# A change to a kernel

A Trainium2 kernel in raw Bass. Each change is traced through the code before it is run; then its result is given, and at the end why.

## The inputs

From the reference program:

~~~python
kernel_name = 'mk_decoder_preln_d1_seqx_r8_6cd3f8'
~~~

The reference program's inputs, by name, type and shape:

~~~text
x: float32 [8, 128, 256]
ctx_2048: float32 [8, 128, 256]
L0_attn_Wq: float32 [256, 256]
L0_attn_bq: float32 [256]
L0_attn_Wk: float32 [256, 64]
L0_attn_bk: float32 [64]
L0_attn_Wv: float32 [256, 64]
L0_attn_bv: float32 [64]
L0_attn_Wo: float32 [256, 256]
L0_attn_bo: float32 [256]
L0_ffn_gate_w: float32 [16, 256]
L0_ffn_sgate_w: float32 [1, 256]
L0_ffn_w13: float32 [16, 352, 256]
L0_ffn_w2: float32 [16, 256, 176]
L0_ffn_shared_gate_up_w: float32 [1408, 256]
L0_ffn_shared_down_w: float32 [256, 704]
~~~

## The kernel

This version passes the check below. Parts that the changes do not touch are left out, as marked.

~~~python
from contextlib import ExitStack
import numpy as np
import concourse.bass as bass
from concourse import mybir
F32 = mybir.dt.float32
F32R = mybir.dt.float32r
BF16 = mybir.dt.bfloat16
U32 = mybir.dt.uint32
U16 = mybir.dt.uint16
I32 = mybir.dt.int32
ALU = mybir.AluOpType
ACT = mybir.ActivationFunctionType
AX = mybir.AxisListType
B, T, D = 8, 128, 256
NH, DH, NG = 16, 16, 4
PAD = 32
BLK = 4
TILES = 4
STK = 64
# ... lines 20 to 23 left out
NE, HE, HS = 16, 176, 704
SC = -(-HS // 128)
# ... lines 26 to 44 left out
SCALE = DH ** -0.5
EPS = 1e-5
# ... lines 47 to 53 stand in the diff
        def sb(name, shape, dt=F32):
            return ctx.enter_context(nc.sbuf_tensor(name, shape, dt))
        def bank(name, dt=F32):
            return ctx.enter_context(nc.psum_tensor(name, [128, 2048 // mybir.dt.size(dt)], dt))
        def sem(name):
            return ctx.enter_context(nc.semaphore(name))
        base = -(-nc.sbuf_base // 32) * 32
        cursor = [base]
        def place(name, shape, dt=F32):
            n = 1
            for extent in shape[1:]:
                n *= extent
            at = cursor[0]
            cursor[0] = at + -(-n * mybir.dt.size(dt) // 32) * 32
            return nc.alloc_sbuf_tensor_at(name, shape, dt, offset=at)
        ident = place("ident", [128, 128])
# ... lines 70 to 92 left out
        neg_max = place("neg_max", [128, TILES, BLK])
# ... lines 94 to 114 left out
        after = place("after", [NE, NBLK])
# ... lines 116 to 166 left out
        cursor[0] = max(cursor[0], after_self)
        cross_at = cursor[0]
# ... lines 169 to 176 stand in the diff
        probs = place("probs", [128, TILES, BLK, 128])
        probs_t = place("probs_t", [128, TILES, BLK, 128])
        values_tc = place("values_tc", [128, BLK, 128])
# ... lines 180 to 194 left out
        ps_s = [pb[g][:, :] for g in range(TILES)]
        ps_x, ps_q, ps_o, ps_w = pb[4], pb[5], pb[6], pb[7]
# ... lines 197 to 209 left out
        x_rest = sem("x_rest")
# ... lines 211 to 218 left out
        pads_ready = sem("pads_ready")
# ... lines 220 to 224 left out
        rstd1_ready = sem("rstd1_ready")
# ... lines 226 to 239 left out
        qt_ready = sem("qt_ready")
        kt_ready = sem("kt_ready")
        scores_psum = [sem("scores_psum_s"), sem("scores_psum_c")]
        max_ready = [sem("max_ready_s"), sem("max_ready_c")]
        probs_ready = [sem("probs_ready_s"), sem("probs_ready_c")]
        probs_t_psum = [sem("probs_t_psum_s"), sem("probs_t_psum_c")]
        probs_t_ready = [[sem("probs_t_ready_s0"), sem("probs_t_ready_s1")],
# ... lines 247 to 251 left out
        attn_ready = [sem("attn_ready_s"), sem("attn_ready_c")]
        attn_t_psum = sem("attn_t_psum")
        attn_t_ready = sem("attn_t_ready")
# ... lines 255 to 259 left out
        rstd_ready = [sem("rstd_ready_s"), sem("rstd_ready_c")]
        xn2_ready = sem("xn2_ready")
# ... lines 262 to 271 stand in the diff
        x3_ready = sem("x3_ready")
        xn3_ready = sem("xn3_ready")
# ... lines 274 to 285 left out
        scattered = sem("scattered")
# ... lines 287 to 324 left out
        SELF, CROSS = 0, 1
        @block.sync
        def _(sp):
            sp.dma_start(x[:, 0:2, 0:D], x_in[0:2].rearrange("b p d -> p b d")).then_inc(x_first, 16)
            sp.dma_start(wqkv[:, :, :], wqkv_in.rearrange("(k p) n -> p k n", p=128)).then_inc(wqkv_loaded, 16)
            sp.dma_start(rope[:, :, :], rope_in).then_inc(rope_loaded, 16)
            sp.dma_start(x[:, 2:B, 0:D], x_in[2:B].rearrange("b p d -> p b d")).then_inc(x_rest, 16)
            sp.dma_start(ctx_sb[:, :, :], ctx_in.rearrange("b p d -> p b d")).then_inc(ctx_loaded, 16)
            sp.dma_start(gate[:, :, :], gate_in.rearrange("(k p) n -> p k n", p=128)).then_inc(gate_loaded, 16)
            sp.dma_start(iota[:, :], iota_in.partition_broadcast(128)).then_inc(gate_loaded, 16)
            sp.dma_start(tri[:, :, :].bitcast(U16), tri_in).then_inc(gate_loaded, 16)
            sp.dma_start(upto[:, :], upto_in).then_inc(gate_loaded, 16)
            sp.dma_start(x[:, 0:B, D + TOPK:XW], picks_in).then_inc(gate_loaded, 16)
            sp.dma_start(dump[:, :], dump_in).then_inc(gate_loaded, 16)
            sp.dma_start(sw_raw[:, :], shared_in[0]).then_inc(sw_loaded, 16)
# ... lines 340 to 345 stand in the diff
                sp.dma_start(sw_raw[:, :], shared_in[c]).then_inc(sw_loaded, 16)
                if c == 1:
                    sp.dma_start(x_slots[EMPTY:EMPTY + 128, :], zero_b[:, :].bitcast(F32)).then_inc(rows_zeroed, 16)
                for e in range(NZERO * (c - 1), NZERO * c):
                    if e < NE:
# ... lines 351 to 356 stand in the diff
            def load_rows(n):
                if n >= RB:
                    sp.wait_ge(xbt_psum, n - RB + 1)
                    sp.wait_ge(ids_ready, n - RB + 1)
                row = sp.value_load(table[0:1, NBLK + n:NBLK + n + 1], min_val=0, max_val=EMPTY)
                sp.dma_start(xb[:, n % RB, :], x_slots[bass.ds(row, 128), :]).then_inc(xb_loaded[n % RB], 16)
            def load_down(n):
                if n >= RB:
                    sp.wait_ge(yb_psum, n - RB + 1)
                e = sp.value_load(table[0:1, n:n + 1], min_val=0, max_val=NE - 1)
                sp.dma_start(w2[:, n % RB, :, :].rearrange("p k d -> p (k d)"),
                             w2_in[bass.ds(e, 1)].rearrange("e p k d -> p (e k d)")).then_inc(w2_loaded[n % RB], 16)
            sp.wait_ge(x3_ready, B)
            sp.wait_ge(table_ready, 3)
            for n in range(RB - 1):
                load_down(n)
            sp.wait_ge(scattered, 16 * TOPK * B)
# ... lines 374 to 390 left out
        def _(pool):
# ... lines 392 to 394 left out
            pool.memset(k_stk[:, :, :].bitcast(F32), 0.0).then_inc(pads_ready, 1)
            pool.memset(v_pad[:, :, :], 1.0).then_inc(pads_ready, 1)
            pool.wait_ge(pads_ready, 4)
            pool.wait_ge(var1_ready, 1)
            pool.tensor_tensor(rstd1[:, 0:2], ve1[:, 0:2], expo[:, 0:2], ALU.pow).then_inc(rstd1_ready, 1)
            pool.wait_ge(ident_loaded, 16)
            pool.tensor_copy(ident_b[:, :], ident[:, :]).then_inc(ident_b_ready, 1)
            def turn(f):
# ... lines 403 to 410 left out
                if not isinstance(f, int) or f:
                    pool.wait_ge(qk_low, 2 * f)
                pool.tensor_tensor(qk[:, :], turned[:, :], swapped[:, :], ALU.add).then_inc(qk_ready, 1)
# ... lines 414 to 420 stand in the diff
            pool.wait_ge(wo_loaded, 32)
            for b in range(B):
# ... lines 423 to 429 stand in the diff
                                   ).then_inc(rstd_ready[kind], 1)
            def pad_context(c):
                if not isinstance(c, int) or c:
                    pool.wait_ge(values_psum[CROSS], 2 * c)
# ... lines 434 to 453 stand in the diff
                pool.wait_ge(swh_ready, c + 1)
                pool.tensor_tensor(sw_l[:, bass.ds(c, 1), :].rearrange("p c n -> p (c n)"), sw_raw[:, :],
                                   sw_h[:, bass.ds(c, 1), :].rearrange("p c n -> p (c n)").bitcast(F32), ALU.subtract
                                   ).then_inc(swl_ready, 1)
            def keep_rows(b):
                pool.wait_ge(xn3_ready, b + 1)
                pool.tensor_copy(x[:, bass.ds(b, 1), 0:D].rearrange("p b d -> p (b d)"), xn3[:, :]).then_inc(xn3_kept, 1)
            def scatter(b):
                for k in range(TOPK):
# ... lines 463 to 497 stand in the diff
            keep_rows(B - 2)
            scatter(3)
            split_shared(SC - 1)
            pool.wait_ge(xn3_kept, B - 1)
            pool.wait_ge(slots_ready, 2)
            scatter(4)
            inverse_deviation(CROSS, B - 1)
            keep_rows(B - 1)
            scatter(5)
            scatter(6)
# ... lines 508 to 518 left out
        def _(act):
            act.dma_start(ident[:, :], ident_in).then_inc(ident_loaded, 16)
            act.dma_start(bqkv[:, :], bqkv_in.partition_broadcast(128)).then_inc(rope_loaded, 16)
            act.dma_start(masks[:, :, :].bitcast(U16), masks_in).then_inc(masks_loaded, 16)
            act.dma_start(bo[:, :], bo_in.partition_broadcast(128)).then_inc(wo_loaded, 16)
            act.dma_start(wo[:, :, :], wo_in.rearrange("(k p) n -> p k n", p=128)).then_inc(wo_loaded, 16)
            def front_a(f):
                act.wait_ge(xt1_psum, f + 1)
                act.activation(xt1[:, :, :], ps_w[:, 0:KC * 128].rearrange("p (k n) -> p k n", k=KC), ACT.Copy
                               ).then_inc(xt1_ready, 1)
            def front_c(f, u):
                act.wait_ge(q_psum, 2 * f + u + 1)
                act.activation(qt[:, u, :, :], ps_q[:, :].rearrange("p (j n) -> p j n", j=BLK), ACT.Copy, scale=SCALE
                               ).then_inc(qt_ready, 1)
            def cross_q(c, u):
# ... lines 534 to 550 stand in the diff
                               ).then_inc(probs_t_ready[kind][g // 2], 1)
            def take_values(kind, b):
                act.wait_ge(values_psum[kind], 2 * b + 2)
                act.activation((values_t if kind == SELF else values_tc)[:, :, :],
                               ps_o[:, :].rearrange("p (j n) -> p j n", j=BLK), ACT.Copy).then_inc(values_taken[kind], 1)
            def take_attn_t(b):
                act.wait_ge(attn_t_psum, b + 1)
                act.activation(attn_t[:, :, :], ps_x[:, 0:KC * 128].rearrange("p (k n) -> p k n", k=KC), ACT.Copy
                               ).then_inc(attn_t_ready, 1)
            def take_xth(b, source):
                act.wait_ge(xt3_psum, b + 1)
                act.activation(xth[:, :, bass.ds(b * T, T)],
                               source[:, 0:KC * 128].rearrange("p (k n) -> p k n", k=KC), ACT.Copy
                               ).then_inc(xth_ready, 1)
            def route_exps(i):
                bs = LOTS[i]
                act.wait_ge(shifted_ready, i + 1)
                act.activation(ex[:, bs, :], ex[:, bs, :], ACT.Exp).then_inc(exps_ready, 1)
                act.activation(ex_g[:, bs], logits_of(i)[:, :, NE], ACT.Exp, scale=-1.0).then_inc(exps_ready, 1)
            def iteration(t, cross_on, tail_on, lot=None):
# ... lines 571 to 601 stand in the diff
            front_c(0, 0)
            front_c(0, 1)
# ... lines 604 to 614 left out
            def high_hidden(n):
# ... lines 616 to 618 left out
                act.activation(hid_h[:, n % 2, :], hid[:, n % 2, :], ACT.Copy).then_inc(hidh_ready, 1)
            def take_y(half):
                act.wait_ge(down_done, (half + 1) * SC)
# ... lines 622 to 632 stand in the diff
            gate(0)
# ... lines 634 to 680 left out
        def _(dve):
# ... lines 682 to 688 left out
            def first_norms(bs):
                done = bs.start
                for b in range(bs.start, bs.stop):
                    dve.bn_stats(stat1[:, b, :], x[:, b, 0:D]).then_inc(stats1_ready, 1)
                for b in range(bs.start, bs.stop):
                    dve.wait_ge(stats1_ready, done + b + 1)
                    dve.bn_aggr(mv1[:, b, :], stat1[:, b, :]).then_inc(stats1_ready, 1)
                dve.wait_ge(stats1_ready, 2 * bs.stop)
                dve.tensor_scalar(ve1[:, bs], mv1[:, bs, 1], EPS, None, ALU.add).then_inc(var1_ready, 1)
            def front_n(f):
                if not isinstance(f, int) or f:
                    dve.wait_ge(xt1_psum, f)
                dve.tensor_scalar(xn1[:, :], one(x[:, :, 0:D], f), mv1[:, bass.ds(f, 1), 0], rstd1[:, bass.ds(f, 1)], ALU.subtract, ALU.mult).then_inc(xn1_ready, 1)
            def front_r(f):
                dve.wait_ge(qkv_psum, f + 1)
                dve.tensor_tensor(qkv[:, :], ps_w[:, 0:QKV], bqkv[:, :], ALU.add).then_inc(qkv_ready, 1)
# ... lines 705 to 709 left out
            def front_p(f):
                queries, keys, q_parts, k_parts = stacks()
                dve.wait_ge(qk_ready, f + 1)
                dve.tensor_copy(q_parts[:, :, 0:2, :], queries.unsqueeze(2).broadcast_to([128, NH, 2, DH])
                                ).then_inc(qk_high, 1)
                dve.tensor_copy(k_parts[:, :, 0:3:2, :], keys.unsqueeze(2).broadcast_to([128, NG, 2, DH])
                                ).then_inc(qk_high, 1)
            def front_l(f):
                queries, keys, q_parts, k_parts = stacks()
# ... lines 719 to 723 left out
            def front_v(f):
                if not isinstance(f, int) or f:
                    dve.wait_ge(values_psum[SELF], 2 * f)
                dve.tensor_copy(v_pad[:, :, 0:DH], qkv[:, ROT:QKV].rearrange("p (g d) -> p g d", g=NG)
                                ).then_inc(v_ready, 1)
# ... lines 729 to 739 stand in the diff
                                ).then_inc(probs_t_ready[kind][g // 2], 1)
            def normalise(kind, b, inverse, result):
                dve.wait_ge(rows_psum[kind], b + 1)
                heads = ps_o[:, :].rearrange("p (h c) -> p h c", h=NH)
                dve.reciprocal(inverse[:, :], heads[:, :, DH]).then_inc(inv_ready[kind], 1)
                dve.wait_ge(inv_ready[kind], b + 1)
                if kind == SELF:
                    heads = heads.rearrange("p (j g) c -> p j g c", j=BLK)
                    dve.tensor_tensor(result[:, :].rearrange("p (g j d) -> p j g d", g=NG, j=BLK), heads[:, :, :, 0:DH],
                                      inverse[:, :].rearrange("p (j g) -> p j g", j=BLK).unsqueeze(3).broadcast_to([128, BLK, NG, DH]),
                                      ALU.mult).then_inc(attn_ready[kind], 1)
                else:
                    dve.tensor_tensor(result[:, :].rearrange("p (h d) -> p h d", h=NH), heads[:, :, 0:DH],
                                      inverse[:, :].unsqueeze(2).broadcast_to([128, NH, DH]), ALU.mult
                                      ).then_inc(attn_ready[kind], 1)
            def carry_wait(i):
                dve.memset(spare[:, i:i + 1], 0.0)
            def statistics(kind, b):
                rows_ready = (x2_ready, x3_ready)[kind]
                dve.wait_ge(rows_ready, b + 1)
                carry_wait(2 * kind)
                dve.bn_stats(stat2[:, kind, :], one(x2, b)).then_inc(stat_ready[kind], 1)
                dve.wait_ge(stat_ready[kind], b + 1)
                carry_wait(2 * kind + 1)
                dve.bn_aggr(mv2[:, kind, :], stat2[:, kind, :]).then_inc(mv_ready[kind], 1)
                dve.wait_ge(mv_ready[kind], b + 1)
                dve.tensor_scalar(ve2[:, kind:kind + 1], mv2[:, kind, 1:2], EPS, None, ALU.add
                                  ).then_inc(ve_ready[kind], 1)
            def cross_rows(b):
                normalise(CROSS, b, inv_c, attn_c)
                dve.wait_ge(attn_ready[CROSS], b + 1)
                dve.tensor_tensor(one(x2, b), attn_c[:, :], one(x2, b), ALU.add).then_inc(x3_ready, 1)
            def third_norm(b):
                dve.wait_ge(rstd_ready[CROSS], b + 1)
                dve.tensor_scalar(xn3[:, :], one(x2, b), mv2[:, CROSS, 0:1], rstd2[:, CROSS:CROSS + 1],
                                  ALU.subtract, ALU.mult).then_inc(xn3_ready, 1)
            def second_norm(b):
                dve.wait_ge(rstd_ready[SELF], b + 1)
                dve.tensor_scalar(xn2[:, :], one(x2, b), mv2[:, SELF, 0:1], rstd2[:, SELF:SELF + 1],
                                  ALU.subtract, ALU.mult).then_inc(xn2_ready, 1)
            def stack_queries(b):
# ... lines 781 to 790 stand in the diff
                cols = bass.ds(b * T, T)
                dve.tensor_tensor(xtl[:, :, cols], source[:, 0:KC * 128].rearrange("p (k n) -> p k n", k=KC),
                                  xth[:, :, cols].bitcast(F32), ALU.subtract).then_inc(xtl_ready, 1)
# ... lines 794 to 801 left out
            def route_top(i):
# ... lines 803 to 805 left out
                dve.tensor_reduce(ex_sum[:, bs], ex[:, bs, :], AX.X, ALU.add).then_inc(chain1, 1)
# ... lines 807 to 827 left out
            def route_slots(i):
# ... lines 829 to 832 left out
                link(dve.tensor_tensor(picked[:, 0:nb, :, :], picked[:, 0:nb, :, :],
                                       ranks_of(i).unsqueeze(2).broadcast_to([128, nb, TOPK, NE]), ALU.mult))
                link(dve.tensor_reduce(slot_s[:, bs, :], picked[:, 0:nb, :, :], AX.X, ALU.add))
                dve.scalar_tensor_tensor(slots[:, TOPK * bs.start:TOPK * bs.stop].rearrange("p (b k) -> p b k", k=TOPK),
                                         top_f[:, bs, 0:TOPK], float(REGION), slot_s[:, bs, :], ALU.mult, ALU.add
# ... lines 838 to 871 stand in the diff
                    route_top(lot)
                normalise(SELF, t, inv, attn)
                if cross_on:
                    take_probs_t(CROSS, t - 1, 0)
                if not last:
                    front_k(t + 1)
                if cross_on:
# ... lines 879 to 900 stand in the diff
            front_n(0)
            dve.wait_ge(rope_loaded, 32)
            front_r(0)
            dve.wait_ge(pads_ready, 4)
            front_p(0)
            front_l(0)
            front_v(0)
# ... lines 908 to 914 stand in the diff
            dve.tensor_tensor(gate_l[:, :, :], gate[:, :, :], gate_h[:, :, :].bitcast(F32), ALU.subtract
                              ).then_inc(gate_l_ready, 1)
            iteration(1, True, False)
            dve.wait_ge(rstd1_ready, 3)
# ... lines 919 to 960 left out
            def finish(half):
                dve.wait_ge(down_done, (half + 1) * SC)
# ... lines 963 to 971 left out
            second_norm(B - 1)
            stack_queries(B - 1)
            cross_rows(B - 2)
# ... lines 975 to 982 stand in the diff
            route_top(1)
# ... lines 984 to 1067 left out
        def _(pe):
            def front_a(f):
                pe.wait_ge(xn1_ready, f + 1)
                if not isinstance(f, int) or f >= 2:
                    pe.wait_ge(x2_ready, f - 1)
                for k in range(KC):
                    ins = pe.transpose(ps_w[:, 128 * k:128 * k + 128], xn1[:, 128 * k:128 * k + 128], ident[:, :])
                ins.then_inc(xt1_psum, 1)
            def front_b(f):
                pe.wait_ge(xt1_ready, f + 1)
                for k in range(KC):
                    ins = pe.matmul(ps_w[:, 0:QKV], xt1[:, k, :], wqkv[:, k, :], start=k == 0, stop=k == KC - 1)
                ins.then_inc(qkv_psum, 1)
            def stacked(parts, first):
                return parts[:, first:first + 2, :].rearrange("p h s -> p (h s)").bitcast(F32)
            def front_c(f, u):
# ... lines 1084 to 1086 left out
                elif not isinstance(f, int) or f >= 2:
                    pe.wait_ge(qtc_ready, 2 * (f - 1))
                for j in range(BLK):
                    first = 2 * BLK * u + 2 * j
# ... lines 1091 to 1096 left out
            def scores(kind, b, u):
                queries = qt if kind == SELF else qtc
                for g in (2 * u, 2 * u + 1):
                    pe.matmul(ps_s[g], ident_b[:, :], masks[:, kind, :], start=True, stop=False)
                for j in range(BLK):
                    for g in (2 * u, 2 * u + 1):
                        rows = slice(STK * (g % 2), STK * (g % 2) + STK)
                        keys = kt[rows, u, :] if kind == SELF else ktc[rows, u, j, :]
                        ins = pe.matmul(ps_s[g][:, 128 * j:128 * j + 128], queries[rows, u, j, :], keys,
# ... lines 1106 to 1117 stand in the diff
                for g in (2 * u, 2 * u + 1):
                    out_rows = slice(PAD * g, PAD * g + PAD)
                    if kind == SELF:
# ... lines 1121 to 1133 left out
            def turn_attn(b):
                pe.wait_ge(attn_ready[SELF], b + 1)
# ... lines 1136 to 1138 left out
            def project(b):
                pe.wait_ge(attn_t_ready, b + 1)
                if isinstance(b, int) and b == B - 1:
                    pe.wait_ge(x2_ready, b)
                else:
                    pe.wait_ge(kt_ready, b + 2)
# ... lines 1145 to 1161 stand in the diff
                    pe.wait_ge(qtc_ready, 2 * c + 1)
                else:
                    pe.wait_ge(qt_ready, 2 * (min(c, B - 2) + 2 if isinstance(c, int) else c + 2))
                for j in range(BLK):
                    first = BLK * j + 2 * u
                    ins = pe.transpose(ps_q[:, 128 * j:128 * j + 128], stacked(qc_stk, first), ident[:, :])
                ins.then_inc(qc_psum, 1)
# ... lines 1169 to 1182 left out
            def logits(i):
                pe.wait_ge(gate_l_ready, 1)
                bs = LOTS[i]
                pe.wait_ge(xtl_ready, bs.stop)
                for b in range(bs.start, bs.stop):
                    at = LOGITS_AT[i] + NG2 * (b - bs.start)
                    cols = slice(T * b, T * b + T)
                    ins = three(ps_r[i][:, at:at + NG2],
                                [(xth[:, k, cols], gate_h[:, k, :]) for k in range(KC)],
                                [(xtl[:, k, cols], gate_l[:, k, :]) for k in range(KC)], True, True)
                ins.then_inc(logits_psum, 1)
            def ranks(i):
# ... lines 1195 to 1201 left out
                for b in range(bs.stop - 1):
                    later = max(b + 1, bs.start)
                    n = bs.stop - later
                    ins = pe.matmul(ps_r[i][:, at + NE * (later - bs.start):at + NE * nb].rearrange("p (b e) -> p b e", e=NE),
                                    tri[:, 1, :], mask[:, b, :].unsqueeze(1).broadcast_to([128, n, NE]),
                                    start=False, stop=b == bs.stop - 2)
                ins.then_inc(rank_psum, 1)
# ... lines 1209 to 1273 stand in the diff
                                    start=b == 0, stop=b == B - 1)
                ins.then_inc(counts_psum, 1)
# ... lines 1276 to 1301 left out
            pe.wait_ge(pads_ready, 4)
# ... lines 1303 to 1308 left out
            front_c(0, 1)
            keep_clock(WARM[3])
            pe.wait_ge(ident_b_ready, 1)
# ... lines 1312 to 1318 stand in the diff
            iteration(B - 2, True, True, 0)
            iteration(B - 1, True, True)
# ... lines 1321 to 1328 left out
            def turn_rows(half, pair):
                m = 2 * half + pair
                pe.wait_ge(yt_ready, 2 * half + 2)
                for i in range(2):
                    for k in range(KC):
                        at = T * (2 * pair + i)
                        ins = pe.transpose(ps_rows[pair][:, D * i + 128 * k:D * i + 128 * k + 128], y_t[:, k, at:at + T],
                                           ident[:, :])
# ... lines 1337 to 1354 stand in the diff
            rows_of(1)
            ranks(1)
            turn_values(CROSS, B - 1)
            rows_of(2)
            pe.wait_ge(attn_ready[CROSS], B)
# ... lines 1360 to 1446 left out
def bf16_bits(table):
    return (table.astype(np.float32).view(np.uint32) >> 16).astype(np.uint16)
def lay_out(inputs):
# ... lines 1450 to 1455 stand in the diff
    got["bqkv_in"] = np.concatenate([a["L0_attn_bq"][columns], a["L0_attn_bk"], a["L0_attn_bv"]])
    got["wo_in"] = a["L0_attn_Wo"]
    got["bo_in"] = a["L0_attn_bo"]
# ... lines 1459 to 1463 left out
    got["rope_in"] = np.stack([np.tile(np.concatenate([cos, cos], 1), (1, heads)),
                               np.tile(np.concatenate([-sin, sin], 1), (1, heads))], axis=1).astype(f)
    i, j = np.arange(T)[:, None], np.arange(T)[None, :]
    seen = [(i >= j) & ((j >= i - 64) | (j < 4)), i >= j]
    got["masks_in"] = np.stack([np.tile(np.where(s, 0.0, MASKED), (1, BLK)) for s in seen], axis=1)
# ... lines 1469 to 1485 left out
    got["upto_in"] = np.concatenate([e[:, None] <= e[None, :], np.ones((NE, 128)), np.tile(n, (NE, 1))], axis=1).astype(f)
# ... lines 1487 to 1502 left out
    decoder_layer(nc, out=out, **args)
    r = run_bass_kernel_spmd(nc, [{f"{k}_dram": v for k, v in arrays.items()}], core_ids=[0])
    return r.results[0]["out_dram"]
~~~

## The check

Each version is built for the chip and then run in the instruction-level simulator with its race detector on. The run must end, and the outputs must be finite and agree with the reference within bounds. A version can fail by a data race, a semaphore race, a deadlock, NaN or inf, wrong values, a read of memory that it has not written, or a refusal by the build. The simulator fills memory that was never written with NaN and refuses most reads of bytes that still belong to an earlier tile.

## Change 1, to the kernel above

~~~diff
--- before.py
+++ after.py
@@ -47,7 +47,7 @@
 MASKED = -1e30
 LATER = (slice(2, 4), slice(4, B))
 WARM = (13, 3, 22, 3)
-def decoder_layer(nc, x_in, ctx_in, wqkv_in, bqkv_in, wo_in, bo_in, rope_in, masks_in, gate_in,
+def decoder_layer(nc, x_in, ctx_in, ctxt_in, wqkv_in, bqkv_in, wo_in, bo_in, rope_in, masks_in, gate_in,
                   w13_in, w2_in, shared_in, ident_in, iota_in, tri_in, upto_in, table_in, picks_in, dump_in, packs_in, out):
     ctx = ExitStack()
     with ctx:
@@ -169,8 +169,7 @@
         ctx_sb = place("ctx_sb", [128, B, D])
         xn2 = place("xn2", [128, D])
         qc_stk = place("qc_stk", [128, NH, STK], F32R)
-        ctx_rows = place("ctx_rows", [128, D])
-        c_stk = place("c_stk", [128, NH, STK], F32R)
+        ctxt = place("ctxt", [128, 2, BLK, 128])
         c_pad = place("c_pad", [128, BLK, TILES, PAD])
         qtc = place("qtc", [128, 2, BLK, 128], F32R)
         ktc = place("ktc", [128, 2, BLK, 128], F32R)
@@ -262,10 +261,8 @@
         xn2_high = sem("xn2_high")
         xn2_low = sem("xn2_low")
         c_pad_ready = sem("c_pad_ready")
-        ctx_rows_ready = sem("ctx_rows_ready")
-        ctx_high = sem("ctx_high")
-        ctx_low = sem("ctx_low")
-        ct_psum = sem("ct_psum")
+        ctxt_loaded = sem("ctxt_loaded")
+        ktc_high = sem("ktc_high")
         ktc_ready = sem("ktc_ready")
         qc_psum = sem("qc_psum")
         qtc_ready = sem("qtc_ready")
@@ -340,6 +337,13 @@
             for i in range(4):
                 es = slice(4 * i, 4 * i + 4)
                 sp.dma_start(w13[:, es, :, :], w13_in[:, es, :, :]).then_inc(w13_loaded, 16)
+            def load_keys(c):
+                if c:
+                    sp.wait_ge(ktc_ready, 2 * c)
+                sp.dma_start(ctxt[:, :, :, :].rearrange("p u j n -> p (u j n)"), ctxt_in[c]).then_inc(ctxt_loaded, 16)
+            load_keys(0)
+            load_keys(1)
+            load_keys(2)
             sp.wait_ge(zeros_ready, 1)
             for c in range(1, SC):
                 sp.wait_ge(swl_ready, c)
@@ -351,6 +355,7 @@
                         sp.dma_start(x_slots[REGION * e:REGION * e + REGION, :].rearrange("(p r) d -> p r d", p=128),
                                      zero_b[:, :].bitcast(F32).unsqueeze(1).broadcast_to([128, REGION // 128, XW])
                                      ).then_inc(rows_zeroed, 16)
+                load_keys(c + 2)
             sp.wait_ge(swl_ready, SC)
             sp.dma_start(ends[:, :, :, :], table_in).then_inc(table_loaded, 16)
             sp.dma_start(packs[:, :], packs_in).then_inc(table_loaded, 16)
@@ -414,7 +419,6 @@
             pool.wait_ge(rope_loaded, 32)
             turn(0)
             pool.memset(qc_stk[:, :, :].bitcast(F32), 0.0).then_inc(pads_ready, 1)
-            pool.memset(c_stk[:, :, :].bitcast(F32), 0.0).then_inc(pads_ready, 1)
             pool.memset(c_pad[:, :, :, :], 1.0).then_inc(pads_ready, 1)
             pool.wait_ge(x_first, 16)
             pool.wait_ge(x_rest, 16)
@@ -423,7 +427,7 @@
                 ins = pool.tensor_tensor(x2[:, b, :], x[:, b, 0:D], bo[:, :], ALU.add)
             ins.then_inc(xb_ready, 1)
             pool.wait_ge(ctx_loaded, 16)
-            pool.wait_ge(pads_ready, 7)
+            pool.wait_ge(pads_ready, 6)
             def inverse_deviation(kind, b):
                 pool.wait_ge(ve_ready[kind], b + 1)
                 pool.tensor_tensor(rstd2[:, kind:kind + 1], ve2[:, kind:kind + 1], expo[:, 0:1], ALU.pow
@@ -434,20 +438,18 @@
                 pool.tensor_copy(c_pad[:, :, :, 0:DH],
                                  ctx_sb[:, bass.ds(c, 1), :].rearrange("p b (j g d) -> p (b j) g d", j=BLK, g=TILES)
                                  ).then_inc(c_pad_ready, 1)
-            def stack_context(c):
-                first = isinstance(c, int) and c == 0
-                source = ctx_sb[:, bass.ds(c, 1), :]
-                parts = c_stk[:, :, :].rearrange("p h (s d) -> p h s d", d=DH)
-                if not first:
-                    pool.wait_ge(ct_psum, 2 * c)
-                    pool.wait_ge(ctx_low, c)
-                pool.tensor_copy(parts[:, :, 0:3:2, :], source.rearrange("p b (h d) -> p (b h) d", h=NH)
-                                 .unsqueeze(2).broadcast_to([128, NH, 2, DH])).then_inc(ctx_high, 1)
-                pool.tensor_copy(ctx_rows[:, :], source.rearrange("p b d -> p (b d)")).then_inc(ctx_rows_ready, 1)
-                pool.wait_ge(ctx_high, c + 1)
-                pool.wait_ge(ctx_rows_ready, c + 1)
-                pool.tensor_tensor(parts[:, :, 1, :], ctx_rows[:, :].rearrange("p (h d) -> p h d", h=NH),
-                                   parts[:, :, 0, :].bitcast(F32), ALU.subtract).then_inc(ctx_low, 1)
+            def split_keys(c):
+                pool.wait_ge(ctxt_loaded, 16 * c + 16)
+                if not isinstance(c, int) or c:
+                    pool.wait_ge(scores_psum[CROSS], 4 * c)
+                if not isinstance(c, int) or c:
+                    pad_context(c - 1)
+                pool.tensor_copy(ktc[:, :, :, :], ctxt[:, :, :, :]).then_inc(ktc_high, 1)
+                pool.wait_ge(ktc_high, c + 1)
+                for low in (slice(PAD, STK), slice(STK + PAD, 2 * STK)):
+                    pool.tensor_tensor(ktc[low, :, :, :], ctxt[low, :, :, :], ktc[low, :, :, :].bitcast(F32), ALU.subtract
+                                       ).then_inc(ktc_ready, 1)
+                pool.wait_ge(ktc_ready, 2 * c + 2)
             def split_shared(c):
                 pool.wait_ge(sw_loaded, 16 * c + 16)
                 pool.tensor_copy(sw_h[:, bass.ds(c, 1), :].rearrange("p c n -> p (c n)"), sw_raw[:, :]).then_inc(swh_ready, 1)
@@ -463,35 +465,33 @@
                     pool.indirect_dma_start(x_slots[:, :], bass.IndirectOffsetOnAxis(slots[:, TOPK * b + k:TOPK * b + k + 1], 0),
                                             x[:, b, :], None).then_inc(scattered, 16)
             def iteration(t, cross_on, tail_on):
-                if cross_on:
-                    pad_context(t - 1)
+                if tail_on:
+                    split_shared(t - 2)
                 turn(t + 1)
                 if tail_on:
                     inverse_deviation(CROSS, t - 2)
-                stack_context(t)
-                if not tail_on:
+                else:
                     pool.wait_ge(var1_ready, 2 + t)
                     pool.tensor_tensor(rstd1[:, LATER[t]], ve1[:, LATER[t]], expo[:, LATER[t]], ALU.pow
                                        ).then_inc(rstd1_ready, 1)
+                split_keys(t)
                 if tail_on:
                     keep_rows(t - 2)
-                    split_shared(t - 2)
                 inverse_deviation(SELF, t)
             iteration(0, False, False)
             iteration(1, True, False)
             with pool.Fori(2, B - 1) as t:
                 iteration(t, True, True)
-            pad_context(B - 2)
             pool.wait_ge(rows_zeroed, 16 * (NE + 1))
             pool.wait_ge(gate_loaded, 96)
             pool.wait_ge(xn3_kept, LOT)
             pool.wait_ge(slots_ready, 1)
             scatter(0)
             inverse_deviation(CROSS, B - 3)
-            stack_context(B - 1)
+            split_keys(B - 1)
             keep_rows(B - 3)
+            inverse_deviation(SELF, B - 1)
             scatter(1)
-            inverse_deviation(SELF, B - 1)
             pad_context(B - 1)
             scatter(2)
             inverse_deviation(CROSS, B - 2)
@@ -534,17 +534,12 @@
                 act.wait_ge(qc_psum, 2 * c + u + 1)
                 act.activation(qtc[:, u, :, :], ps_q[:, :].rearrange("p (j n) -> p j n", j=BLK), ACT.Copy, scale=SCALE
                                ).then_inc(qtc_ready, 1)
-            def cross_k(c, u):
-                act.wait_ge(ct_psum, 2 * c + u + 1)
-                act.activation(ktc[:, u, :, :], ps_x[:, :].rearrange("p (j n) -> p j n", j=BLK), ACT.Copy
-                               ).then_inc(ktc_ready, 1)
-            def exps(kind, b, u):
-                for g in (2 * u, 2 * u + 1):
-                    act.wait_ge(max_ready[kind], 4 * b + g + 1)
-                    for j in range(BLK):
-                        ins = act.activation(probs[:, g, j, :], ps_s[g][:, 128 * j:128 * j + 128], ACT.Exp,
-                                             bias=neg_max[:, g, j:j + 1])
-                    ins.then_inc(probs_ready[kind], 1)
+            def exps(kind, b, g):
+                act.wait_ge(max_ready[kind], 4 * b + g + 1)
+                for j in range(BLK):
+                    ins = act.activation(probs[:, g, j, :], ps_s[g][:, 128 * j:128 * j + 128], ACT.Exp,
+                                         bias=neg_max[:, g, j:j + 1])
+                ins.then_inc(probs_ready[kind], 1)
             def take_probs_t(kind, b, g):
                 act.wait_ge(probs_t_psum[kind], 4 * b + g + 1)
                 act.activation(probs_t[:, g, :, :], ps_s[g].rearrange("p (j n) -> p j n", j=BLK), ACT.Copy
@@ -571,31 +566,33 @@
                 last = isinstance(t, int) and t == B - 1
                 if tail_on:
                     take_values(CROSS, t - 2)
+                if not last:
+                    front_a(t + 1)
+                for g in range(TILES):
+                    exps(SELF, t, g)
                 if lot is not None:
                     route_exps(lot)
-                exps(SELF, t, 0)
-                if not last:
-                    front_a(t + 1)
-                if cross_on:
-                    cross_k(t - 1, 0)
+                if cross_on:
                     cross_q(t - 1, 0)
-                exps(SELF, t, 1)
-                if cross_on:
-                    cross_k(t - 1, 1)
+                take_probs_t(SELF, t, 2)
+                take_probs_t(SELF, t, 3)
+                if cross_on:
                     cross_q(t - 1, 1)
-                take_probs_t(SELF, t, 2)
+                    exps(CROSS, t - 1, 0)
                 take_values(SELF, t)
                 if cross_on:
-                    exps(CROSS, t - 1, 0)
+                    exps(CROSS, t - 1, 1)
                 if tail_on:
                     take_xth(t - 2, ps_x)
                 if cross_on:
-                    exps(CROSS, t - 1, 1)
-                take_attn_t(t)
+                    exps(CROSS, t - 1, 2)
+                    exps(CROSS, t - 1, 3)
                 if not last:
                     front_c(t + 1, 0)
+                take_attn_t(t)
                 if cross_on:
                     take_probs_t(CROSS, t - 1, 2)
+                    take_probs_t(CROSS, t - 1, 3)
                 if not last:
                     front_c(t + 1, 1)
             front_a(0)
@@ -622,11 +619,12 @@
                 act.activation(y_t[:, 0, :], ps_y[0][:, :], ACT.Copy).then_inc(yt_ready, 1)
             take_values(CROSS, B - 2)
             for u in range(2):
-                cross_k(B - 1, u)
                 cross_q(B - 1, u)
-            take_xth(B - 2, ps_x)
             exps(CROSS, B - 1, 0)
             exps(CROSS, B - 1, 1)
+            take_xth(B - 2, ps_x)
+            exps(CROSS, B - 1, 2)
+            exps(CROSS, B - 1, 3)
             route_exps(1)
             take_probs_t(CROSS, B - 1, 1)
             take_probs_t(CROSS, B - 1, 2)
@@ -729,11 +727,10 @@
             def front_k(f):
                 dve.wait_ge(k_psum, f + 1)
                 dve.tensor_copy(kt[:, :, :], ps_w[:, 0:256].rearrange("p (u n) -> p u n", u=2)).then_inc(kt_ready, 1)
-            def row_max(kind, b, u):
-                for g in (2 * u, 2 * u + 1):
-                    dve.wait_ge(scores_psum[kind], 4 * b + g + 1)
-                    dve.tensor_reduce(neg_max[:, g, :], ps_s[g].rearrange("p (j n) -> p j n", j=BLK), AX.X, ALU.max,
-                                      negate=True).then_inc(max_ready[kind], 1)
+            def row_max(kind, b, g):
+                dve.wait_ge(scores_psum[kind], 4 * b + g + 1)
+                dve.tensor_reduce(neg_max[:, g, :], ps_s[g].rearrange("p (j n) -> p j n", j=BLK), AX.X, ALU.max,
+                                  negate=True).then_inc(max_ready[kind], 1)
             def take_probs_t(kind, b, g):
                 dve.wait_ge(probs_t_psum[kind], 4 * b + g + 1)
                 dve.tensor_copy(probs_t[:, g, :, :], ps_s[g].rearrange("p (j n) -> p j n", j=BLK)
@@ -781,10 +778,10 @@
                 queries = xn2[:, :].rearrange("p (h d) -> p h d", h=NH)
                 parts = qc_stk[:, :, :].rearrange("p h (s d) -> p h s d", d=DH)
                 dve.wait_ge(xn2_ready, b + 1)
-                dve.tensor_copy(parts[:, :, 0:2, :], queries.unsqueeze(2).broadcast_to([128, NH, 2, DH])
+                dve.tensor_copy(parts[:, :, 0:3:2, :], queries.unsqueeze(2).broadcast_to([128, NH, 2, DH])
                                 ).then_inc(xn2_high, 1)
                 dve.wait_ge(xn2_high, b + 1)
-                dve.tensor_tensor(parts[:, :, 2, :], queries, parts[:, :, 0, :].bitcast(F32), ALU.subtract
+                dve.tensor_tensor(parts[:, :, 1, :], queries, parts[:, :, 0, :].bitcast(F32), ALU.subtract
                                   ).then_inc(xn2_low, 1)
             def take_xtl(b, source):
                 dve.wait_ge(xth_ready, b + 1)
@@ -838,34 +835,38 @@
                                          ).then_inc(slots_ready, 1)
             def iteration(t, cross_on, tail_on, lot=None):
                 last = isinstance(t, int) and t == B - 1
+                if cross_on:
+                    second_norm(t - 1)
+                    stack_queries(t - 1)
+                for g in range(TILES):
+                    row_max(SELF, t, g)
                 if last:
                     route_slots(0)
-                if cross_on:
-                    second_norm(t - 1)
                 if lot is not None:
                     route_shift(lot)
-                row_max(SELF, t, 0)
-                if cross_on:
-                    stack_queries(t - 1)
-                row_max(SELF, t, 1)
+                if not last:
+                    front_r(t + 1)
+                if not tail_on:
+                    dve.wait_ge(x_rest, 16)
+                    first_norms(LATER[t])
+                take_probs_t(SELF, t, 0)
+                take_probs_t(SELF, t, 1)
                 if tail_on:
                     cross_rows(t - 2)
-                take_probs_t(SELF, t, 0)
+                    statistics(CROSS, t - 2)
+                if cross_on:
+                    row_max(CROSS, t - 1, 0)
+                    row_max(CROSS, t - 1, 1)
                 if not last:
-                    front_r(t + 1)
-                take_probs_t(SELF, t, 1)
-                if tail_on:
-                    statistics(CROSS, t - 2)
-                take_probs_t(SELF, t, 3)
-                if cross_on:
-                    row_max(CROSS, t - 1, 0)
+                    front_p(t + 1)
                 if tail_on:
                     third_norm(t - 2)
+                if cross_on:
+                    row_max(CROSS, t - 1, 2)
                 if not last:
-                    front_p(t + 1)
                     front_l(t + 1)
                 if cross_on:
-                    row_max(CROSS, t - 1, 1)
+                    row_max(CROSS, t - 1, 3)
                 if tail_on:
                     take_xtl(t - 2, ps_x)
                 if lot is not None:
@@ -879,22 +880,17 @@
                     take_probs_t(CROSS, t - 1, 1)
                 if not last:
                     front_v(t + 1)
-                if cross_on:
-                    take_probs_t(CROSS, t - 1, 3)
                 if lot is not None:
                     route_pick(lot)
-                if not tail_on:
-                    dve.wait_ge(x_rest, 16)
-                    first_norms(LATER[t])
+                if isinstance(t, int) and t < B - 2:
+                    dve.wait_ge(rstd1_ready, 2)
+                if not isinstance(t, int) or t < B - 2:
+                    front_n(t + 2)
                 dve.wait_ge(wo_psum, t + 1)
                 if isinstance(t, int):
                     dve.wait_ge(xb_ready, 1)
                 dve.tensor_tensor(one(x2, t), ps_w[:, 0:D], one(x2, t), ALU.add).then_inc(x2_ready, 1)
                 statistics(SELF, t)
-                if isinstance(t, int) and t < B - 2:
-                    dve.wait_ge(rstd1_ready, 2)
-                if not isinstance(t, int) or t < B - 2:
-                    front_n(t + 2)
             dve.wait_ge(x_first, 16)
             first_norms(slice(0, 2))
             dve.wait_ge(rstd1_ready, 1)
@@ -908,7 +904,7 @@
             front_k(0)
             front_n(1)
             iteration(0, False, False)
-            dve.wait_ge(pads_ready, 7)
+            dve.wait_ge(pads_ready, 6)
             dve.wait_ge(gate_loaded, 96)
             dve.tensor_copy(gate_h[:, :, :], gate[:, :, :]).then_inc(gate_h_ready, 1)
             dve.wait_ge(gate_h_ready, 1)
@@ -975,8 +971,10 @@
             statistics(CROSS, B - 2)
             third_norm(B - 2)
             row_max(CROSS, B - 1, 0)
+            row_max(CROSS, B - 1, 1)
             take_xtl(B - 2, ps_x)
-            row_max(CROSS, B - 1, 1)
+            row_max(CROSS, B - 1, 2)
+            row_max(CROSS, B - 1, 3)
             route_shift(1)
             take_probs_t(CROSS, B - 1, 0)
             take_probs_t(CROSS, B - 1, 3)
@@ -1106,12 +1104,11 @@
                                         start=False, stop=j == BLK - 1)
                         if j == BLK - 1:
                             ins.then_inc(scores_psum[kind], 1)
-            def transpose_probs(kind, b, u):
-                for g in (2 * u, 2 * u + 1):
-                    pe.wait_ge(probs_ready[kind], 4 * b + g + 1)
-                    for j in range(BLK):
-                        ins = pe.transpose(ps_s[g][:, 128 * j:128 * j + 128], probs[:, g, j, :], ident[:, :])
-                    ins.then_inc(probs_t_psum[kind], 1)
+            def transpose_probs(kind, b, g):
+                pe.wait_ge(probs_ready[kind], 4 * b + g + 1)
+                for j in range(BLK):
+                    ins = pe.transpose(ps_s[g][:, 128 * j:128 * j + 128], probs[:, g, j, :], ident[:, :])
+                ins.then_inc(probs_t_psum[kind], 1)
             def values(kind, b, u):
                 pe.wait_ge(probs_t_ready[kind][u], 2 * b + 2)
                 pe.wait_ge(v_ready if kind == SELF else c_pad_ready, b + 1)
@@ -1145,17 +1142,6 @@
                 for k in range(KC):
                     ins = pe.matmul(ps_w[:, 0:D], attn_t[:, k, :], wo[:, k, :], start=k == 0, stop=k == KC - 1)
                 ins.then_inc(wo_psum, 1)
-            def cross_keys(c, u):
-                pe.wait_ge(ctx_high, c + 1)
-                pe.wait_ge(ctx_low, c + 1)
-                if u:
-                    pe.wait_ge(ktc_ready, 2 * c + 1)
-                else:
-                    pe.wait_ge(attn_t_ready, c + 1)
-                for j in range(BLK):
-                    first = BLK * j + 2 * u
-                    ins = pe.transpose(ps_x[:, 128 * j:128 * j + 128], stacked(c_stk, first), ident[:, :])
-                ins.then_inc(ct_psum, 1)
             def cross_queries(c, u):
                 pe.wait_ge(xn2_low, c + 1)
                 if u:
@@ -1209,65 +1195,66 @@
             def iteration(t, cross_on, tail_on, lot=None):
                 c = t - 1
                 last = isinstance(t, int) and t == B - 1
-                if lot is not None:
-                    logits(lot)
                 pe.wait_ge(qt_ready, 2 * t + 1)
                 pe.wait_ge(kt_ready, t + 1)
                 scores(SELF, t, 0)
+                if not last:
+                    front_a(t + 1)
+                pe.wait_ge(qt_ready, 2 * t + 2)
+                scores(SELF, t, 1)
+                if lot is not None:
+                    logits(lot)
+                if not last:
+                    front_b(t + 1)
+                transpose_probs(SELF, t, 0)
+                transpose_probs(SELF, t, 1)
+                if cross_on:
+                    cross_queries(c, 0)
                 if tail_on:
                     turn_values(CROSS, t - 2)
-                pe.wait_ge(qt_ready, 2 * t + 2)
-                scores(SELF, t, 1)
-                if not last:
-                    front_a(t + 1)
+                transpose_probs(SELF, t, 2)
+                transpose_probs(SELF, t, 3)
+                if cross_on:
+                    pe.wait_ge(ktc_ready, 2 * t)
+                    pe.wait_ge(qtc_ready, 2 * t - 1)
+                    pe.wait_ge(probs_t_ready[SELF][0], 2 * t + 2)
+                    scores(CROSS, c, 0)
+                    cross_queries(c, 1)
+                if tail_on:
+                    pe.wait_ge(attn_ready[CROSS], t - 1)
+                values(SELF, t, 0)
+                values(SELF, t, 1)
+                if cross_on:
+                    pe.wait_ge(qtc_ready, 2 * t)
+                    scores(CROSS, c, 1)
                 if lot is not None:
                     pe.wait_ge(exps_ready, 2 * lot + 2)
                 if last:
                     pe.wait_ge(slots_ready, 1)
-                if cross_on:
-                    cross_keys(c, 0)
-                    cross_queries(c, 0)
-                transpose_probs(SELF, t, 0)
-                if not last:
-                    front_b(t + 1)
-                if cross_on:
-                    cross_keys(c, 1)
-                    cross_queries(c, 1)
-                transpose_probs(SELF, t, 1)
-                if cross_on:
-                    pe.wait_ge(qtc_ready, 2 * t - 1)
-                    pe.wait_ge(ktc_ready, 2 * t - 1)
-                    pe.wait_ge(probs_t_ready[SELF][0], 2 * t + 2)
-                    scores(CROSS, c, 0)
-                if tail_on:
-                    pe.wait_ge(attn_ready[CROSS], t - 1)
-                values(SELF, t, 0)
-                values(SELF, t, 1)
-                if cross_on:
-                    pe.wait_ge(qtc_ready, 2 * t)
-                    pe.wait_ge(ktc_ready, 2 * t)
-                if cross_on:
-                    scores(CROSS, c, 1)
                 if tail_on:
                     third_norm(t - 2, ps_x)
+                if cross_on:
+                    transpose_probs(CROSS, c, 0)
                 turn_values(SELF, t)
+                if cross_on:
+                    transpose_probs(CROSS, c, 1)
                 if not last:
                     front_c(t + 1, 0)
                 if cross_on:
-                    transpose_probs(CROSS, c, 0)
+                    transpose_probs(CROSS, c, 2)
                 if tail_on:
                     pe.wait_ge(xtl_ready, t - 1)
                 turn_attn(t)
                 if cross_on:
-                    transpose_probs(CROSS, c, 1)
+                    transpose_probs(CROSS, c, 3)
+                if not last:
+                    front_c(t + 1, 1)
                 project(t)
+                if cross_on:
+                    values(CROSS, c, 0)
+                    values(CROSS, c, 1)
                 if lot is not None:
                     ranks(lot)
-                if not last:
-                    front_c(t + 1, 1)
-                if cross_on:
-                    values(CROSS, c, 0)
-                    values(CROSS, c, 1)
             def count_experts():
                 for b in range(B):
                     ins = pe.matmul(ps_t[0:NE, COUNTS_AT:COUNTS_AT + 1], mask[:, b, :], tri[:, 1, 0:1],
@@ -1312,7 +1299,7 @@
             pe.wait_ge(masks_loaded, 16)
             pe.wait_ge(wo_loaded, 32)
             iteration(0, False, False)
-            pe.wait_ge(pads_ready, 7)
+            pe.wait_ge(pads_ready, 6)
             iteration(1, True, False)
             with pe.Fori(2, B - 2) as t:
                 iteration(t, True, True)
@@ -1337,18 +1324,17 @@
                 ins.then_inc(rows_turned, 1)
             turn_values(CROSS, B - 2)
             for u in range(2):
-                cross_keys(B - 1, u)
                 cross_queries(B - 1, u)
+            pe.wait_ge(ktc_ready, 2 * B)
             scores(CROSS, B - 1, 0)
             pe.wait_ge(qtc_ready, 2 * B)
-            pe.wait_ge(ktc_ready, 2 * B)
             third_norm(B - 2, ps_x)
             scores(CROSS, B - 1, 1)
             pe.wait_ge(x2_ready, B)
             logits(1)
             rows_of(0)
-            transpose_probs(CROSS, B - 1, 0)
-            transpose_probs(CROSS, B - 1, 1)
+            for g in range(TILES):
+                transpose_probs(CROSS, B - 1, g)
             pe.wait_ge(attn_ready[CROSS], B - 1)
             values(CROSS, B - 1, 0)
             values(CROSS, B - 1, 1)
@@ -1450,6 +1436,9 @@
     a = {k: np.asarray(v) for k, v in inputs.items()}
     f = np.float32
     got = {"x_in": a["x"], "ctx_in": a["ctx_2048"]}
+    keys = a["ctx_2048"].reshape(B, T, BLK, 2, 2, DH).transpose(0, 4, 5, 3, 2, 1)
+    keys = np.stack([keys, keys, keys, np.zeros_like(keys)], axis=2)
+    got["ctxt_in"] = keys.reshape(B, 128, 2 * BLK * 128)
     heads = np.arange(NH).reshape(2, 2, BLK).transpose(0, 2, 1).reshape(-1)
     columns = (heads[:, None] * DH + np.arange(DH)).reshape(-1)
     got["wqkv_in"] = np.concatenate([a["L0_attn_Wq"][:, columns], a["L0_attn_Wk"], a["L0_attn_Wv"]], axis=1)
~~~

### Trace

1. Hunks in order.
- Signature gains `ctxt_in`.
- `ctx_rows` and `c_stk` leave; `ctxt` [128,2,4,128] arrives.
- Four semaphores go; `ctxt_loaded` and `ktc_high` come.
- SP gains `load_keys(0..2)`, then `load_keys(c + 2)` in the shared loop.
- Pool: one pad memset removed, `pads_ready` 7 becomes 6, `stack_context` becomes `split_keys`, and `pad_context(c - 1)` moves inside it.
- ACT: `cross_k` removed, `exps` per g, new order.
- DVE: `row_max` per g, query stack positions swapped, new order; `front_n` and `first_norms` move.
- PE: `cross_keys` removed, `transpose_probs` per g, new order; the tail is adapted.
- Host: `ctxt_in` is built.

2. Space. Removed are 1024 + 4096 bytes per partition; added are 2·4·128·4 = 4096. The region shrinks by 1 KiB. Later overlays at `cross_at` are not printed, so how they line up with the shifted buffers cannot be settled here.

3. Is the host layout what the matmul expects? The reshape gives (b, T, j, u, r, d), and the transpose gives (b, r, d, u, j, T). The stack on axis 2 makes the partition 64r + 16s + d and the free index (u, j, n). The old transposes took heads `first = BLK * j + 2 * u` and first+1, which is head 4j + 2u + r. `scores` reads `ktc[rows, u, j, :]` with rows of 64, so the layouts agree.

4. Do high and low parts still pair? Keys: s = 0, 1 hold the rounded high part. Partitions 32–63 and 96–127 (s = 2, 3) become ctxt − high; s = 3 is 0 − 0. Queries: `parts[:, :, 0:3:2, :]` is high and `parts[:, :, 1, :]` is low, with s = 3 left zero by the `qc_stk` memset. The products are hi·hi, lo·hi and hi·lo. That is the split product needed, so values hold.

5. Operands of the subtraction: Pool, all in SBUF, in0, in1 and out on the same partitions starting at 32 or 96. GpSimd touches no PSUM. The in-place read of `ktc` follows `pool.wait_ge(ktc_high, c + 1)`, the completion wait that the Trainium skill's GPSIMD page asks for between dependent Pool instructions across cores.

6. Does the single `ctxt` buffer race? `load_keys(c)` waits `ktc_ready` 2c. For c = 1 that is 2, both subtractions of split 0; for c = 7 it is 14. Split c first waits `ctxt_loaded` 16c + 16. Only one DMA is therefore in flight on that semaphore, and the full 16 is awaited each time. No partial count can satisfy a wait.

7. Can `ktc` be overwritten under PE? Split c waits `scores_psum[CROSS]` 4c. Each cross score pass increments four times, so 4c covers batch c−1; the Trainium skill says matmuls finish in program order. PE reads after `ktc_ready` 2t, which is split t−1. Both directions are covered.

8. Does SP lock up? `load_keys(2)` needs `ktc_ready` 4, which is split 1 in Pool iteration 1. That split needs cross scores 0 in PE iteration 1, whose inputs are split 0 and `rstd_ready[SELF]` 1, both from Pool iteration 0. Then c = 1 needs `swl_ready` 1 from `split_shared(0)`, at t = 2, whose load was issued at the top. `split_shared(1)` at t = 3 needs `sw_loaded` 32, issued before `load_keys(3)`. At c = 5, `swl_ready` 5 comes at t = 6; the last zeroing is issued before `load_keys(7)` waits for 14, also t = 6. Pool's `rows_zeroed` wait afterwards is reachable.

9. Pool order inside t: `turn(t+1)` needs DVE `front_r`, and the cross deviation needs `statistics(CROSS, t-2)`; both precede DVE's `third_norm`. Then `split_keys(t)` waits cross scores t−1, which need nothing Pool does later in t. `pad_context(t-1)` waits `values_psum[CROSS]` 2(t−1), for t = 2 the value 2, from iteration 1. `values(CROSS, t-1)` at PE's end needs that pad; no cycle. In the tail, split 7 pads context 6 and a separate `pad_context(B - 1)` follows, so `c_pad_ready` reaches 8.

10. `pads_ready`: four before, then `qc_stk` and `c_pad` make 6. The three changed waits match.

11. The removed `cross_keys` carried `attn_t_ready` c+1, protecting `ps_x`. Who guards `third_norm(t - 2, ps_x)` now? `project(t-1)` waited `attn_t_ready` t earlier on PE, so ACT's read is over. `turn_attn(t)` follows `pe.wait_ge(xtl_ready, t - 1)`, and xtl itself waits xth. The bank stays ordered.

12. Routing bank `ps_r[0]` is not printed. Before, `logits` ran ahead of the `qt_ready` waits and `front_a` ran ahead of the `exps_ready` wait; that fits the `ps_x` bank and not `ps_q` or `ps_w`. Both routing waits now stand before `third_norm`, the first remaining `ps_x` write. `logits(0)` itself comes after `project(B-3)`, so `ps_x` is idle. Read this way no collision arises, though the allocation line is unseen.

13. Score banks. `scores(CROSS, c, 0)` waits `probs_t_ready[SELF][0]` 2t+2, copied by DVE g 0 and 1. `scores(CROSS, c, 1)` follows `values(SELF, t, 1)`, which waits index 1, copied by ACT g 2 and 3. The next `scores(SELF)` follows `values(CROSS)`, which waited for all four copies. `probs` and `neg_max` are reused only after the transposes that waited `probs_ready`. The orders hold.

14. ACT and PE cross-order for a middle t = 3. ACT copies xt1, does four exps, `cross_q(2,0)`, two copies, `cross_q(2,1)`. PE issues front_a, front_b, transposes 0–1, `cross_queries(2,0)`, transposes 2–3, cross scores 0, `cross_queries(2,1)`: each ACT wait finds its producer ahead. ACT's `exps(CROSS,2,0)` precedes `take_values(SELF,3)`; it needs only `row_max`, whose DVE predecessors (`cross_rows(1)`, `statistics`) depend on the earlier `turn_values(CROSS,1)`. Then `take_xth` needs PE `third_norm` after scores 1, which needs `qtc_ready` 6, already given. No loop.

15. End of t: PE `front_c(t+1,0)` comes before `turn_attn`, and ACT likewise does `front_c` before `take_attn_t`. `project` waits `kt_ready` t+2 from DVE `front_k`. Earlier `front_c(t+1,1)` came after that wait, so the k transposes must belong to u = 0. `ps_o`: cross values follow `turn_attn`'s `attn_ready[SELF]`; self values follow `attn_ready[CROSS]` t−1.

16. Moved DVE work. `front_n(t+2)` waits `xt1_psum` t+2, done in t; `front_a(t+1)` still waits `x2_ready` t before writing `ps_w`. `stack_queries(t-1)` at the top of t overwrites `qc_stk`; the previous iteration's `wo_psum` wait lies after PE's `cross_queries(t-2,1)`. `first_norms` precedes Pool's `var1_ready` wait without depending on it.

17. Tail: `scores(CROSS, 7, 0)` waits `ktc_ready` 16 from split 7, whose needs (`ctxt_loaded` 128, scores 28) come from SP and PE iteration 7. `third_norm(B-2)` sits before scores 1; ACT's `take_xth` after exps 1 and DVE's `take_xtl` after row_max 1 match it.

18. Weighing: no printed line yields a fault. The riskiest new access is Pool's in-place split of single-buffered `ktc`, closed by `pool.wait_ge(scores_psum[CROSS], 4 * c)`; the refill of `ctxt` is closed by `sp.wait_ge(ktc_ready, 2 * c)`. Remaining doubt lies in the unprinted overlays and bank map. The forecast is a pass.

Verdict before the run: it passes the check (chance of passing: 82 in 100).

### Result

The version failed with a data race.

~~~text
RaceCondition: Serialization hazard (Pool instruction with Q7 core 2 reading SBUF partitions 32-47 then Pool instruction with Q7 core 0 reading SBUF partitions 32-47): the earlier instruction completes at semaphore $190 >= 64 and engine Pool has only waited for $190 >= 0 when the current instruction issues; two Q7 cores both reading, or both writing, the same 16 SBUF partitions at the same time can corrupt data and hang the Pool engine (seen on trn2 hardware). Make the Pool engine wait for the earlier instruction's completion before it issues the current one.
Earlier instruction:
I-1862 :  PL DMACopy out=[dt.float32@x_slots_set:[[264, 16512], [1, 264]]] in=[dt.float32@x_77_set:[[2112, 128], [1, 264]], dt.uint32@slots_92_set+3:[[32, 128], [1, 1]], R[Pool_last_index_1860]] queue=qPoolDynamic mode=Copy oob_is_err=True cce_op=AluOpType.bypass single_packet=False ant_dge_precooked=False  update:S[scattered]+=16
Current instruction:
I-1871 :  PL TensorTensor wait:S[ktc_high]>=8 out=[dt.float32r@ktc_142_set+32768:[[1024, 32], [1, 1024]]] in=[dt.float32@ctxt_139_set+32768:[[1024, 32], [1, 1024]], dt.float32@ktc_142_set+32768:[[1024, 32], [1, 1024]]] op=AluOpType.subtract  update:S[ktc_ready]++1
~~~

## Trying a fix

Semaphore `$190` is `scattered`. The earlier DMACopy reads `slots` at +3, so it is k = 3 of `scatter(0)`, the fourth DMA, complete at 4 * 16 = 64; Pool has waited for 0. The current TensorTensor is the first subtraction of `split_keys(B - 1)`: `ktc_high` 8, 32 partitions, started at `PAD`. Cores count from that start, so core 0 reads partitions 32-47, which core 2 reads for the DMA. The `ktc_high` wait does not cover an asynchronous DMA. The change replaced full-partition `stack_context(B - 1)` with `split_keys(B - 1)` behind `scatter(0)`; the slice at 96 has the same fault. Either a completion wait or an order without a scatter before the split would cure it. Moving `scatter(0)` behind it adds no wait, and the split's closing `ktc_ready` wait covers the reverse order.

~~~diff
--- before.py
+++ after.py
@@ -487,7 +487,7 @@
             pool.wait_ge(xn3_kept, LOT)
             pool.wait_ge(slots_ready, 1)
-            scatter(0)
             inverse_deviation(CROSS, B - 3)
             split_keys(B - 1)
+            scatter(0)
             keep_rows(B - 3)
             inverse_deviation(SELF, B - 1)
~~~

No printed Pool scatter is then in flight when either subtraction issues, and both subtractions are complete at `ktc_ready` 16 before `scatter(0)`. The split needs nothing from the scatter, and the printed wait on `scattered` asks for the full total, which is unchanged. All later printed Pool operands cover partitions from 0. No space or count moves. The risk is a fault later in the tail, such as an unprinted overlay shifted by 1 KiB, that this failure hid. Chance of passing: 80 in 100.

The patched version passed the check.

The run confirms that this order passes the check; the patched version was not run on a chip. The slice at 96 drew no message of its own, and the one move covers both slices. The patch cures the fault, and all of the change's work stays. It gives up issuing the first scatter before `inverse_deviation(CROSS, B - 3)` and the split. A wait for `scattered` 64 ahead of the last split's subtractions is another place to mend.

## Why change 1 failed

The rule, from the message, is that two Q7 cores must not both read, or both write, the same 16 partitions at once. In the passing kernel `stack_context(B - 1)` also followed `scatter(0)`, but its operands span all 128 partitions from 0, so each core kept its own 16. A chip can be harmed too: the hazard, corrupt data or a hung Pool engine, is real on trn2.

The trace in hindsight. Step 5 stopped short: what it states holds, but it does not close the hazard. It noted operands "on the same partitions starting at 32 or 96" and closed on `pool.wait_ge(ktc_high, c + 1)`. It did not ask which cores serve an operand that starts at 32, nor which other Pool work could still be reading those partitions.

Step 17 then visited `split_keys(B - 1)` in the tail and checked only `ctxt_loaded`, scores and `ktc_ready`. It never named the call `scatter(0)` two lines above. The printed code shows `pool.indirect_dma_start` reading `slots[...]` and incrementing `scattered`, while no printed Pool line between the two calls waits on it. The Trainium skill's GPSIMD page warns that consecutive Pool instructions are no barrier between cores, which was a reason to look at this pair. The count from the start partition and the rule against two reads are what the message adds.

Step 18 called the in-place split of `ktc` the riskiest access, which is the right instruction, but closed it with `scores_psum`, a wait about PE. Its statement that no printed line yields a fault was false, and its remaining doubt went to unprinted overlays and banks while both calls of the pair are in the printed diff. The recounted semaphore numbers in steps 6 to 9 and 17 hold.

To carry over. When a change gives a GpSimd compute instruction a start partition other than 0, recount which core serves which partitions. Then look for every other Pool instruction, compute or indirect DMA, in which a different core reads the partitions that this one reads, or writes those that it writes, and check that Pool waits for the earlier one's completion before it issues the later one. A wait on the previous compute instruction does not cover an outstanding indirect DMA.
